# Graph edge sum/max aggregation, node MLP, layer norms, top-two expert FFN

A Trainium2 kernel in raw Bass, and a series of changes to it. Each change is traced through the code, then its result is given.

The kernel normalises node rows, scans the edges in chunks for running sums and maxima, gathers each node's last edge row, and runs a two-layer MLP on the result. A second normalisation, a top-two router, per-slot expert matmuls and a final weighted combine with a third normalisation follow. The five instruction streams in one `nc.Block()` run independently, so every handover goes through a named semaphore raised by `then_inc` or `sem_inc` and awaited by `wait_ge`. Most working tiles exist twice, indexed by `b`, and `in_pairs` unrolls each loop given to it by two so that a wait on a count such as `i + 1` also frees the tile used two steps earlier. `hold` is the wait that also counts into `passed`, and `Steps` counts the marked instructions of one engine so that a later instruction can wait for earlier ones.

## The inputs

The reference program's inputs, by name, type and shape:

~~~text
x: float32 [6250, 256]
src: int32 [100000]
dst: int32 [100000]
edge_attr_96: float32 [100000, 96]
L0_gnn_u: float32 [8, 64]
L0_gnn_W1: float32 [608, 1024]
L0_gnn_b1: float32 [1024]
L0_gnn_W2: float32 [1024, 256]
L0_gnn_b2: float32 [256]
L0_ffn_gate_w: float32 [256, 16]
L0_ffn_gate_b: float32 [16]
L0_ffn_w1: float32 [16, 256, 512]
L0_ffn_b1: float32 [16, 512]
L0_ffn_w2: float32 [16, 512, 256]
L0_ffn_b2: float32 [16, 256]
L0_ffn_gamma: float32 [256]
L0_ffn_beta: float32 [256]
~~~

## The kernel

This version passes the check below. Parts that the changes do not touch are left out, as marked.

~~~python
from contextlib import ExitStack
import concourse.bass as bass
from concourse import mybir
ALU = mybir.AluOpType
ACT = mybir.ActivationFunctionType
AX_X = mybir.AxisListType.X
F32 = mybir.dt.float32
I32 = mybir.dt.int32
U32 = mybir.dt.uint32
P = 128
FMAX = 3.4028234663852886e38
EPS = 1e-5
ROUND = 12582912.0
class Area:
    def __init__(self, mem, lo, hi):
        self.mem, self.at, self.hi = mem, lo, hi
    def take(self, *shape, parts=P, dt=F32):
        n = 1
        for s in shape:
            n *= s
        assert self.at + n <= self.hi, (self.at, n, self.hi)
        ap = self.mem[0:parts, self.at:self.at + n]
        self.at += n + n % 2
        if dt is not F32:
            ap = ap.bitcast(dt)
        if len(shape) > 1:
# ... lines 27 to 30 left out
class Steps:
    def __init__(self, eng, sem, base=0):
        self.eng, self.sem, self.base, self.n = eng, sem, base, 0
    def mark(self, ins):
        ins.then_inc(self.sem, 1)
        self.n += 1
        return self.n
    def wait(self, n=None):
        self.eng.wait_ge(self.sem, self.base + (self.n if n is None else n))
def in_pairs(eng, n, body, ahead=0):
    pairs = (n - ahead) // 2
    with eng.Fori(0, pairs) as g:
        body(g * 2, g, 0)
        body(g * 2 + 1, g, 1)
    for i in range(2 * pairs, n):
        body(i, i // 2, i % 2)
def after(i, g, b, n=1):
    return i + n, g + (b + n) // 2, (b + n) % 2
def gnn_moe_kernel(nc, x, dst, edge_attr, u, gW1, gb1, gW2, gb2, gate_w, gate_b,
                   ew1, eb1, ew2, eb2, gamma, beta, out):
    N, D = x.shape
    E, EF = edge_attr.shape
    GF = u.shape[1]
    HID = gW1.shape[1]
    NX, _, FF = ew1.shape
    NT = 125
    TILES = N // NT
    MACROS = TILES // 2
    M = 2 * NT
    DC, HC, FC = D // P, HID // P, FF // P
    T = 80
    PIECES = E // T
    CHUNKS = -(-PIECES // P)
    FULL = CHUNKS - 1
    LASTP = PIECES - FULL * P
    LEVEL = 2
    LEVELS = CHUNKS // LEVEL
    ROWS = 250
    ROWE = E // ROWS
    SB = 5
    SLOT_TILES = (2 * N - NX) // P + NX
    EW = DC * FF + FC * D
    OB = 5
    EJ = NX * TILES
    HID_U = D + 3 * EF
    LINKS = [(lo, min(lo + 512, CHUNKS * P)) for lo in range(0, CHUNKS * P, 512)]
    assert TILES * NT == N and PIECES * T == E and ROWS * ROWE == E and TILES % SB == 0
    s_sum = nc.dram_tensor("run_sum", [E, EF], F32).ap()
    s_max = nc.dram_tensor("run_max", [E, EF], F32).ap()
    carry = nc.dram_tensor("piece_carry", [PIECES, 2 * EF], F32).ap()
    xln_d = nc.dram_tensor("x_normed", [N, D], F32).ap()
    gnn_d = nc.dram_tensor("gnn_out", [N, D], F32).ap()
    x2_d = nc.dram_tensor("x2_normed", [N, D], F32).ap()
    x1b_d = nc.dram_tensor("x1_plus_beta", [N, D], F32).ap()
    ys_d = nc.dram_tensor("expert_rows", [SLOT_TILES * P, D], F32).ap()
    def by_macro(t):
        return t.rearrange("(i a p) d -> i p a d", a=2, p=NT)
    def by_tile(t):
        return t.rearrange("(i p) d -> i p d", p=NT)
# ... lines 90 to 94 left out
    with ExitStack() as ctx:
        def sem(name):
            return ctx.enter_context(nc.semaphore(name))
        TOTAL = 53200
        KEPT = 5600
        mem = ctx.enter_context(nc.sbuf_tensor("mem", [P, TOTAL], F32))
# ... lines 101 to 123 left out
        IX = k.take(TILES, 2, parts=NT, dt=U32)
        rowU = k.take(TILES, parts=NT, dt=U32)
        row_now = [k.take(1, parts=NT, dt=U32) for _ in range(SB)]
        MV = k.take(TILES, 2, parts=NT)
# ... lines 128 to 138 left out
        WN = [k.take(NX, parts=NT) for _ in range(2)]
# ... lines 140 to 156 left out
        EARLY = (LN2 - X2_END) // EW
# ... lines 158 to 163 left out
        WORK = a.at
        XN = [a.take(2, D, parts=NT) for _ in range(2)]
        GM = [a.take(2, EF, parts=NT) for _ in range(2)]
        GS = [a.take(2, EF, parts=NT) for _ in range(2)]
        GC = [a.take(2, 2 * EF, parts=NT) for _ in range(2)]
        IXn = [a.take(2, 2, parts=NT, dt=U32) for _ in range(2)]
        CS = [a.take(2, EF, parts=NT) for _ in range(2)]
        diff, take_c, take_p = (a.take(2, EF, parts=NT) for _ in range(3))
        RAW = [a.take(2, 2, EF, parts=NT) for _ in range(2)]
        NB = [a.take(2, 3, EF, parts=NT) for _ in range(2)]
        XT = [a.take(DC, M) for _ in range(2)]
        AT = [a.take(3, M, parts=EF) for _ in range(2)]
        H = a.take(HC, M)
        GO = [a.take(2, D, parts=NT) for _ in range(2)]
        WORK_END = a.at
# ... lines 179 to 181 left out
        L = a.take(CHUNKS * P, parts=64)
        CT = [a.take(3, P, parts=64) for _ in range(2)]
        CR = [a.take(2, EF) for _ in range(2)]
# ... lines 185 to 190 left out
        SR = [a.take(ROWE, parts=NT, dt=I32) for _ in range(SB)]
        XS = [a.take(2, D, parts=NT) for _ in range(2)]
        XA = [a.take(2, D, parts=NT) for _ in range(2)]
        XO = [a.take(2, D, parts=NT) for _ in range(2)]
# ... lines 195 to 206 left out
        OL = [a.take(OB, P, parts=NT) for _ in range(2)]
        OH = [a.take(OB, SLOT_TILES, parts=NT) for _ in range(2)]
# ... lines 209 to 212 left out
        XG = [a.take(D) for _ in range(2)]
# ... lines 214 to 216 left out
        YO = [a.take(D) for _ in range(2)]
        ER = [a.take(2, D, parts=NT) for _ in range(2)]
        EX = [a.take(D, parts=NT) for _ in range(2)]
        EB = [a.take(D, parts=NT) for _ in range(2)]
# ... lines 221 to 224 left out
        WT = [a.take(P, parts=NX) for _ in range(2)]
        ps = ctx.enter_context(nc.psum_tensor("ps", [P, 8 * 512], F32))
        def bank(n, lo=0, hi=512, parts=P):
            return ps[0:parts, n * 512 + lo:n * 512 + hi]
# ... lines 229 to 245 left out
        st_car = [sem(f"carry_stored{i}") for i in range(2)]
        chunk_done = sem("chunk_in_dram")
        gathered = [sem(f"gathered{i}") for i in range(2)]
        diffed, picked = sem("diffed"), sem("picked")
        pick_step = sem("pick_step")
        ix_copied, carried, joined, node_rows = sem("ix_copied"), sem("carried"), sem("joined"), sem("node_rows")
        turned, turned_out = sem("turned"), sem("turned_out")
        h_psum, h_ready, g_psum, g_out = sem("h_psum"), sem("h_ready"), sem("g_psum"), sem("g_out")
        go_stored = [sem(f"gnn_rows_stored{i}") for i in range(2)]
        ln_got = [sem(f"norm2_rows_got{i}") for i in range(2)]
        ln_read, ln_step, x1b_ready = sem("norm2_rows_read"), sem("norm2_step"), sem("x1b_ready")
        x1b_stored = [sem(f"x1b_stored{i}") for i in range(2)]
        x1_all, sd2_ready, n2_step = sem("x1_all"), sem("norm2_sd_ready"), sem("norm2_rstd_step")
# ... lines 259 to 265 left out
        xt_psum, xt_ready, h1_psum, h1_ready = sem("xt_psum"), sem("xt_ready"), sem("h1_psum"), sem("h1_ready")
        h2_psum, h2_ready, y_psum, y_ready = sem("h2_psum"), sem("h2_ready"), sem("y_psum"), sem("y_ready")
        yo_stored = [sem(f"expert_rows_stored{i}") for i in range(2)]
        ys_all = sem("expert_rows_all")
        pos_copied, er_read = sem("pos_copied"), sem("combine_rows_read")
        er_got = [sem(f"combine_rows_got{i}") for i in range(2)]
        ex_got = [sem(f"combine_x_got{i}") for i in range(2)]
        ws_now, wt_psum, wt_ready, bias_psum, bias_read = sem("ws_now"), sem("wt_psum"), sem("wt_ready"), sem("bias_psum"), sem("bias_read")
        c_step, c_var, c_sd, c_nm, c_norm, c_last, c_out = (sem(f"combine_{n}") for n in ("step", "var", "sd", "shift", "norm", "last", "out"))
        out_stored = [sem(f"out_stored{i}") for i in range(2)]
        dve_free = sem("dve_done_with_route")
        passed = sem("waits_passed")
        def hold(eng, sem, value):
            eng.wait_ge(sem, value)
            eng.sem_inc(passed, 1)
        def row(ap, parts):
            return ap.rearrange("(o n) -> o n", o=1).to_broadcast([parts, ap.shape[0]])
        def spread(ap, axis, n):
            shape = list(ap.shape)
            shape.insert(axis, n)
            return ap.unsqueeze(axis).to_broadcast(shape)
        block = ctx.enter_context(nc.Block())
        @block.sync
        def _(sp):
# ... lines 290 to 293 left out
            def load_x(i, g, b):
                sp.wait_ge(x_seen, i + 1)
                sp.dma_start(XS[b], by_macro(x)[bass.ds(i, 1)]).then_inc(xs_got[b], 16)
# ... lines 297 to 299 left out
            def edge_chunk(s, g, b):
                parts = LASTP if isinstance(s, int) and s == FULL else P
                sp.wait_ge(sum_scanned, s + 1)
                sp.dma_start(sum_q[bass.ds(s * P, parts)], Sb[0:parts]).then_inc(st_sum, 16)
# ... lines 304 to 315 left out
            def expert_weights(e):
                sp.dma_start(wexp1[:, bass.ds(e, 1)], ew1[bass.ds(e, 1)].rearrange("e (c p) f -> p e c f", p=P)).then_inc(w_loaded, 16)
                sp.dma_start(wexp2[:, bass.ds(e, 1)], ew2[bass.ds(e, 1)].rearrange("e (c p) d -> p e c d", p=P)).then_inc(w_loaded, 16)
            for e in range(EARLY):
                expert_weights(e)
            def norm2_rows(i, g, b):
                sp.wait_ge(ln_read, i + 1)
                sp.dma_start(Lx[b], by_macro(x)[bass.ds(i, 1)]).then_inc(ln_got[b], 16)
                sp.dma_start(Ln[b], by_macro(xln_d)[bass.ds(i, 1)]).then_inc(ln_got[b], 16)
                sp.wait_ge(go_stored[b], (g + 2) * 16)
                sp.dma_start(Lg[b], by_macro(gnn_d)[bass.ds(i, 1)]).then_inc(ln_got[b], 16)
            def norm2_load_and_store(i, g, b):
                if not isinstance(i, int) or i + 1 < MACROS:
                    norm2_rows(*after(i, g, b))
                sp.wait_ge(x1b_ready, i + 1)
                sp.dma_start(by_macro(x1b_d)[bass.ds(i, 1)], Lb[b]).then_inc(x1b_stored[b], 16)
# ... lines 332 to 337 left out
            def store_x2(i, g, b):
                sp.wait_ge(x2_rows, i + 1)
                sp.dma_start(by_macro(x2_d)[bass.ds(i, 1)], X2now[b]).then_inc(x2_st[b], 16)
# ... lines 341 to 346 left out
            def store_y(i, g, b):
                sp.wait_ge(y_ready, i + 3)
                sp.dma_start(ys_d[bass.ds(i * P, P)], YO[b]).then_inc(yo_stored[b], 16)
# ... lines 350 to 353 left out
            def load_combine(i, b):
                sp.dma_start(EX[b], by_tile(x2_d)[bass.ds(i, 1)]).then_inc(ex_got[b], 16)
                sp.dma_start(EB[b], by_tile(x1b_d)[bass.ds(i, 1)]).then_inc(ex_got[b], 16)
            load_combine(0, 0)
            load_combine(1, 1)
            def store_out(i, g, b):
                sp.wait_ge(c_out, i + 1)
                sp.dma_start(by_tile(out)[bass.ds(i, 1)], Y4[b]).then_inc(out_stored[b], 16)
                if not isinstance(i, int) or i + 2 < TILES:
                    load_combine(i + 2, b)
# ... lines 364 to 367 left out
        def _(pool):
# ... lines 369 to 375 left out
            st.mark(pool.memset(epsc, EPS))
            st.mark(pool.iota(numbers, pattern=[[1, P]], base=0, channel_multiplier=0,
                              allow_small_or_imprecise_dtypes=True))
            st.mark(pool.iota(node, pattern=[[NT, TILES]], base=0, channel_multiplier=1,
                              allow_small_or_imprecise_dtypes=True))
            st.wait()
            pool.affine_select(out=ident, in_=ident, compare_op=ALU.not_equal, fill=1.0, base=0,
                               pattern=[[-1, P]], channel_multiplier=1)
            pool.affine_select(out=upper, in_=upper, compare_op=ALU.is_gt, fill=0.0, base=0,
                               pattern=[[1, NT]], channel_multiplier=-1)
            pool.affine_select(out=shift, in_=shift, compare_op=ALU.not_equal, fill=1.0, base=1,
                               pattern=[[-1, NT]], channel_multiplier=1)
            pool.affine_select(out=corner, in_=corner, compare_op=ALU.not_equal, fill=1.0, base=-(NT - 1),
                               pattern=[[-1000, NT]], channel_multiplier=1).then_inc(consts, 1)
            pool.wait_ge(rows_ready, 1)
            with pool.Fori(0, TILES // SB) as g:
                for b in range(SB):
                    hold(pool, row_read, g * SB + b + 1)
                    pool.tensor_copy(row_now[b], rowU[:, bass.ds(g * SB + b, 1)]).then_inc(row_copied, 1)
                    hold(pool, row_copied, g * SB + b + 1)
                    pool.indirect_dma_start(out=SR[b], out_offset=None, in_=dst2,
                                            in_offset=bass.IndirectOffsetOnAxis(row_now[b], 0)).then_inc(row_got[b], 16)
            pool.wait_ge(index_ready, 1)
            pool.wait_ge(setup_done, 2)
            def gather(i, g, b):
                level = pool.value_load(gatei[0:1, bass.ds(i, 1)], min_val=1, max_val=LEVELS)
                hold(pool, turned, i + 1)
                pool.tensor_copy(IXn[b], IX[:, bass.ds(2 * i, 2), :]).then_inc(ix_copied, 1)
                pool.wait_ge(ix_copied, i + 1)
                hold(pool, chunk_done, level * LEVEL)
                for lv in range(1, LEVELS + 1):
                    edges, pieces = min(E, lv * LEVEL * P * T), min(PIECES, lv * LEVEL * P)
                    with pool.If(level == lv):
                        for a in range(2):
                            last, before = (bass.IndirectOffsetOnAxis(IXn[b][:, a, n:n + 1], 0) for n in range(2))
                            pool.indirect_dma_start(out=GM[b][:, a, :], out_offset=None, in_=s_max[0:edges], in_offset=last).then_inc(gathered[b], 16)
                            pool.indirect_dma_start(out=GS[b][:, a, :], out_offset=None, in_=s_sum[0:edges], in_offset=last).then_inc(gathered[b], 16)
                            pool.indirect_dma_start(out=GC[b][:, a, :], out_offset=None, in_=carry[0:pieces], in_offset=before).then_inc(gathered[b], 16)
                pool.dma_start(XN[b], by_macro(xln_d)[bass.ds(i, 1)]).then_inc(gathered[b], 16)
            def join(i, g, b):
                before = GC[b][:, :, EF:2 * EF]
                pool.wait_ge(gathered[b], (g + 1) * 7 * 16)
                pool.wait_ge(joined, i + 1)
                pool.tensor_tensor(diff, before, GM[b], ALU.subtract).then_inc(diffed, 1)
                pool.wait_ge(carried, i + 1)
# ... lines 421 to 423 left out
                pool.wait_ge(picked, i + 1)
                pool.tensor_tensor(RAW[b][:, :, 1, :], take_c, take_p, ALU.add).then_inc(joined, 1)
            def gather_and_join(i, g, b):
                gather(i, g, b)
                join(i, g, b)
            pool.sem_inc(joined, 1)
            in_pairs(pool, MACROS, gather_and_join)
            pool.wait_ge(x2_stored, 1)
            pool.wait_ge(slots_ready, 1)
            pool.wait_ge(dve_free, 1)
            def slot_rows(i, g, b):
                hold(pool, xt_psum, i + 1)
                pool.tensor_copy(slot_now[b], slotU[:, bass.ds(i, 1)]).then_inc(slot_copied, 1)
                hold(pool, slot_copied, i + 1)
                pool.indirect_dma_start(out=XG[b], out_offset=None, in_=x2_d,
                                        in_offset=bass.IndirectOffsetOnAxis(slot_now[b], 0)).then_inc(xg_got[b], 16)
            in_pairs(pool, SLOT_TILES, slot_rows)
            pool.wait_ge(ys_all, 1)
            def expert_rows(i, g, b):
                hold(pool, er_read, i + 1)
                pool.tensor_copy(pos_now[b], posU[:, :, bass.ds(i, 1)].rearrange("p k o -> p (k o)")).then_inc(pos_copied, 1)
                hold(pool, pos_copied, i + 1)
                for kk in range(2):
                    pool.indirect_dma_start(out=ER[b][:, kk, :], out_offset=None, in_=ys_d,
                                            in_offset=bass.IndirectOffsetOnAxis(pos_now[b][:, kk:kk + 1], 0)).then_inc(er_got[b], 16)
            in_pairs(pool, TILES, expert_rows)
        @block.scalar
        def _(act):
            def param(dst_ap, src, slow=False):
                act.dma_start(dst_ap, src, allow_slow_non_contiguous=slow).then_inc(ld_par, 16)
            param(W1u, gW1[HID_U:HID_U + GF, :])
# ... lines 455 to 466 left out
            for sm in (xo_stored[0], xo_stored[1], go_stored[0], go_stored[1]):
                act.sem_inc(sm, 16)
            for b in range(2):
                act.dma_start(XA[b], by_macro(x)[b:b + 1]).then_inc(xa_got[b], 16)
            act.wait_ge(var_ready, 1)
            act.activation(sdv, MV[:, :, 1], ACT.Sqrt, bias=epsc[0:NT]).then_inc(sd_ready, 1)
            act.wait_ge(rstd_ready, 1)
            def norm1(i, g, b):
                act.wait_ge(xa_got[b], (g + 1) * 16)
                act.wait_ge(xo_stored[b], (g + 1) * 16)
                for a in range(2):
                    act.activation(XO[b][:, a, :], XA[b][:, a, :], ACT.Identity, bias=nmr[:, bass.ds(2 * i + a, 1)],
                                   scale=rstd[:, bass.ds(2 * i + a, 1)]).then_inc(xo_ready, 1)
                act.wait_ge(xo_ready, 2 * i + 2)
                act.dma_start(by_macro(xln_d)[bass.ds(i, 1)], XO[b]).then_inc(xo_stored[b], 16)
                if not isinstance(i, int) or i + 2 < MACROS:
                    act.dma_start(XA[b], by_macro(x)[bass.ds(i + 2, 1)]).then_inc(xa_got[b], 16)
            in_pairs(act, MACROS, norm1, ahead=2)
            act.wait_ge(xo_stored[0], (MACROS - MACROS // 2 + 1) * 16)
            act.wait_ge(xo_stored[1], (MACROS // 2 + 1) * 16)
            act.sem_inc(setup_done, 1)
            def carry_in(i, g, b):
                act.wait_ge(gathered[b], (g + 1) * 7 * 16)
                for a in range(2):
                    act.activation(CS[b][:, a, :], GC[b][:, a, 0:EF], ACT.Identity, scale=cp[:, bass.ds(2 * i + a, 1)])
                hold(act, diffed, i + 1)
                for a in range(2):
                    act.activation(take_p[:, a, :], diff[:, a, :], ACT.Sign, scale=cp[:, bass.ds(2 * i + a, 1)]).then_inc(pick_step, 1)
                act.wait_ge(pick_step, 3 * i + 2)
                act.activation(take_c, take_p, ACT.Relu).then_inc(pick_step, 1)
                act.wait_ge(pick_step, 3 * i + 3)
                act.activation(take_p, take_c, ACT.Identity, bias=ones[0:NT, 0:1], scale=-1.0).then_inc(carried, 1)
            def mask_rows(i, g, b):
                act.wait_ge(joined, i + 2)
                for a in range(2):
                    j = bass.ds(2 * i + a, 1)
                    act.activation(NB[b][:, a, 0:2, :], RAW[b][:, a, :, :], ACT.Identity, scale=has[:, j])
                    ins = act.activation(NB[b][:, a, 2, :], RAW[b][:, a, 0, :], ACT.Identity, scale=rch[:, j])
                ins.then_inc(node_rows, 1)
            def take_turned(i, g, b):
                act.wait_ge(turned, i + 3)
                act.activation(XT[b], bank(0, 0, DC * M).rearrange("p (c n) -> p c n", c=DC), ACT.Identity)
                act.activation(AT[b][:, 0:2, :], bank(1, 0, 2 * M, EF).rearrange("p (s n) -> p s n", s=2), ACT.Identity)
                act.activation(AT[b][:, 2, :], bank(2, 0, M, EF), ACT.Identity).then_inc(turned_out, 1)
            def relu(i, g, hc):
                act.wait_ge(h_psum, i * HC + hc + 1)
                if hc == 0:
                    act.wait_ge(g_psum, 2 * i + 2)
                act.activation(H[:, hc, :], bank(3 + hc % 2, 0, M), ACT.Relu, bias=cbias[:, hc:hc + 1]).then_inc(h_ready, 1)
# ... lines 516 to 539 left out
            def take_x2(i, g, b):
                act.wait_ge(x2_turned, i + 3)
                act.wait_ge(logits, i + 1)
                act.activation(x2T[b], bank(b, 0, DC * M).rearrange("p (c n) -> p c n", c=DC), ACT.Identity).then_inc(x2_out, 1)
            in_pairs(act, MACROS, take_x2)
            act.wait_ge(gap_ready, 1)
            act.activation(v0[:, 1, :], v0[:, 0, :], ACT.Exp).then_inc(e_gap, 1)
            act.wait_ge(texp_ready, 1)
            def expert_relu(i, g, b):
                e = act.value_load(texp[0:1, bass.ds(i, 1)], min_val=0, max_val=NX - 1)
                act.wait_ge(h2_psum, i + 1)
                act.wait_ge(y_psum, i + 1)
                for c in range(FC):
                    ins = act.activation(hT[b][:, c, :], bank(4 + b, c * P, (c + 1) * P), ACT.Relu,
                                         bias=eb1c[:, bass.ds(e, 1), c])
                ins.then_inc(h2_ready, 1)
            in_pairs(act, SLOT_TILES, expert_relu)
# ... lines 557 to 566 left out
        def _(pe):
            for sm, n in ((turned, 2), (turned_out, 1), (h_ready, 2), (g_psum, 2), (g_out, 1), (logits, 2), (x2_out, 2),
                          (hot_used, 2), (x2_turned, 2), (xt_psum, 2), (xt_ready, 2), (h1_ready, 2), (h2_ready, 2), (y_psum, 2), (y_ready, 2),
                          (bias_read, 2), (wt_psum, 2)):
                pe.sem_inc(sm, n)
            pe.wait_ge(consts, 1)
            pe.wait_ge(heads_f, 1)
            pe.matmul(bank(0, 0, ROWS, NT), ones[0:1, 0:NT], rowF, start=True, stop=True).then_inc(bc_firsts, 1)
# ... lines 575 to 583 left out
            pe.matmul(bank(5, 0, TILES, NT), shift, endn, start=True, stop=False)
            pe.matmul(bank(5, 1, TILES, NT), corner, endn[:, 0:TILES - 1], start=False, stop=True).then_inc(starts_psum, 1)
            pe.wait_ge(index_ready, 1)
            pe.wait_ge(cbias_ready, 1)
            def turn(i, g, b):
                pe.wait_ge(node_rows, i + 1)
                pe.wait_ge(turned_out, i + 1)
                for a in range(2):
                    for c in range(DC):
                        pe.transpose(bank(0, c * M + a * NT, c * M + (a + 1) * NT), XN[b][:, a, c * P:(c + 1) * P], ident[0:NT, 0:NT])
                    for s in range(3):
                        ins = pe.transpose(bank(1 + s // 2, s % 2 * M + a * NT, s % 2 * M + (a + 1) * NT, EF), NB[b][:, a, s, :], ident[0:NT, 0:NT])
                ins.then_inc(turned, 1)
            def layer1(i, g, b):
                pe.wait_ge(turned_out, i + 2)
# ... lines 599 to 606 left out
            def layer2(i, g, b):
                pe.wait_ge(h_ready, i * HC + HC + 2)
                pe.wait_ge(g_out, i + 1)
                for a in range(2):
                    for hc in range(HC):
                        ins = pe.matmul(bank(5 + a, 0, D, NT), H[:, hc, a * NT:(a + 1) * NT], W2[:, hc, :], start=(hc == 0), stop=(hc == HC - 1))
                    ins.then_inc(g_psum, 1)
            def gnn_step(i, g, b):
                layer1(i, g, b)
                if not isinstance(i, int) or i + 1 < MACROS:
                    turn(*after(i, g, b))
                layer2(i, g, b)
# ... lines 619 to 621 left out
            def turn_x2(i, g, b):
                pe.wait_ge(x2_rows, i + 1)
                pe.wait_ge(x2_out, i + 1)
                for a in range(2):
                    for c in range(DC):
                        ins = pe.transpose(bank(b, c * M + a * NT, c * M + (a + 1) * NT), X2now[b][:, a, c * P:(c + 1) * P], ident[0:NT, 0:NT])
                ins.then_inc(x2_turned, 1)
# ... lines 629 to 647 left out
            for kk in range(2):
                def place(n, g, b, kk=kk):
                    pe.wait_ge(oh_ready, n + 1 + kk * (TILES // OB))
                    for m in range(OB):
                        ins = pe.matmul(slots, OL[b][:, m, :], OH[b][:, m, :], start=False, stop=False)
                    ins.then_inc(hot_used, 1)
                in_pairs(pe, TILES // OB, place)
            pe.matmul(slots, zeros[0:NT, 0:P], ones[0:NT, 0:SLOT_TILES], start=False, stop=True).then_inc(slots_psum, 1)
            pe.wait_ge(slots_ready, 1)
            pe.wait_ge(texp_ready, 1)
            pe.wait_ge(w_loaded, 2 * NX * 16)
            def turn_slots(i, g, b):
                pe.wait_ge(xg_got[b], (g + 1) * 16)
                pe.wait_ge(xt_ready, i + 1)
                for c in range(DC):
                    ins = pe.transpose(bank(b, c * P, (c + 1) * P), XG[b][:, c * P:(c + 1) * P], ident)
                ins.then_inc(xt_psum, 1)
            def weights(i, at):
                e = pe.value_load(texp[0:1, bass.ds(i, 1)], min_val=0, max_val=NX - 1)
                return lambda off, n: mem[:, bass.ds(e * EW + (X2_END + at + off), n)]
            def expert1(i, g, b):
                w = weights(i, 0)
                pe.wait_ge(xt_ready, i + 3)
                pe.wait_ge(h1_ready, i + 1)
                for c in range(DC):
                    ins = pe.matmul(bank(2 + b), XgT[b][:, c, :], w(c * FF, FF), start=(c == 0), stop=(c == DC - 1))
                ins.then_inc(h1_psum, 1)
            def turn_hidden(i, g, b):
                pe.wait_ge(h1_ready, i + 3)
                pe.wait_ge(h2_ready, i + 1)
                for c in range(FC):
                    ins = pe.transpose(bank(4 + b, c * P, (c + 1) * P), hraw[b][:, c * P:(c + 1) * P], ident)
                ins.then_inc(h2_psum, 1)
            def expert2(i, g, b):
                w = weights(i, DC * FF)
                pe.wait_ge(h2_ready, i + 3)
                pe.wait_ge(y_ready, i + 1)
                for c in range(FC):
                    ins = pe.matmul(bank(6 + b, 0, D), hT[b][:, c, :], w(c * D, D), start=(c == 0), stop=(c == FC - 1))
                ins.then_inc(y_psum, 1)
            def expert_step(i, g, b):
                turn_hidden(i, g, b)
                if not isinstance(i, int) or i + 1 < SLOT_TILES:
                    expert1(*after(i, g, b))
                if not isinstance(i, int) or i + 2 < SLOT_TILES:
                    turn_slots(*after(i, g, b, 2))
                expert2(i, g, b)
# ... lines 695 to 700 left out
            def bias_rows(i, g, b):
                pe.wait_ge(ws_now, i + 1)
                pe.wait_ge(bias_read, i + 1)
                pe.transpose(bank(b, 0, NT, NX), WN[b], ident[0:NT, 0:NT]).then_inc(wt_psum, 1)
                pe.wait_ge(wt_ready, i + 1)
                pe.matmul(bank(2 + b, 0, D, NT), WT[b][:, 0:NT], eb2r, start=True, stop=True).then_inc(bias_psum, 1)
            in_pairs(pe, TILES, bias_rows)
        @block.vector
        def _(dve):
            for sm, n in ((row_read, SB), (x_seen, 2), (ln_read, 2), (er_read, 2), (c_last, 2)):
                dve.sem_inc(sm, n)
            for sm in (x1b_stored[0], x1b_stored[1], yo_stored[0], yo_stored[1], out_stored[0], out_stored[1],
                       x2_st[0], x2_st[1], st_sum):
                dve.sem_inc(sm, 16)
            st = Steps(dve, dve_setup)
            def op(ins, then=None):
                st.mark(ins)
                st.wait()
            st.mark(dve.memset(Lrow, 0.0))
            dve.wait_ge(ld_dst, 4 * 16)
            dve.tensor_copy(rowF, rowI).then_inc(heads_f, 1)
            st.mark(dve.tensor_copy(tailF, tailI))
            st.wait()
            dve.tensor_tensor(Lrow[:, 1:PIECES], tailF[:, 1:PIECES], tailF[:, 0:PIECES - 1], ALU.is_equal).then_inc(tails_f, 1)
            dve.wait_ge(consts, 1)
            dve.wait_ge(bc_firsts, 1)
            dve.sem_inc(dve_search, 1)
            with dve.Fori(0, TILES) as j:
                dve.wait_ge(dve_search, j + 1)
# ... lines 730 to 734 left out
            dve.tensor_copy(rowU, firsts).then_inc(rows_ready, 1)
            def stats(i, g, b):
                s1 = Steps(dve, stats_step, i * 5)
                dve.wait_ge(xs_got[b], (g + 1) * 16)
                for a in range(2):
                    s1.mark(dve.bn_stats(stat[2 * b + a], XS[b][:, a, :]))
                hold(dve, stats_step, i * 5 + s1.n)
                for a in range(2):
                    s1.mark(dve.bn_aggr(mvt2[b][:, a, :], stat[2 * b + a]))
                s1.wait()
                s1.mark(dve.tensor_copy(MV[:, bass.ds(2 * i, 2), :], mvt2[b]))
                dve.sem_inc(x_seen, 1)
                assert s1.n == 5
            in_pairs(dve, MACROS, stats)
            dve.wait_ge(stats_step, MACROS * 5)
            dve.sem_inc(var_ready, 1)
            with dve.Fori(0, TILES // SB) as g:
                for b in range(SB):
                    dve.wait_ge(row_got[b], (g + 1) * 16)
                    dve.wait_ge(row_read, g * SB + b + SB)
                    dve.scalar_tensor_tensor(out=junk, in0=SR[b], scalar=node[:, bass.ds(g * SB + b, 1)],
                                             in1=ones[0:NT], op0=ALU.is_le, op1=ALU.mult,
                                             accum_out=inrow[:, bass.ds(g * SB + b, 1)]).then_inc(row_read, 1)
            dve.wait_ge(row_read, TILES + SB)
            dve.scalar_tensor_tensor(out=endn, in0=firsts, scalar=float(ROWE), in1=inrow, op0=ALU.mult, op1=ALU.add).then_inc(ends_ready, 1)
            dve.wait_ge(sd_ready, 1)
            op(dve.reciprocal(rstd, sdv))
            op(dve.scalar_tensor_tensor(out=nmr, in0=MV[:, :, 0], scalar=-1.0, in1=rstd, op0=ALU.mult, op1=ALU.mult))
            dve.sem_inc(rstd_ready, 1)
            dve.wait_ge(starts_psum, 1)
            op(dve.tensor_copy(startn, bank(5, 0, TILES, NT)))
            op(dve.tensor_tensor(tA, endn, startn, ALU.subtract))
            op(dve.tensor_scalar(has, tA, 1.0, None, ALU.min))
            op(dve.tensor_scalar(tA, tA, 1.0, None, ALU.max))
            op(dve.reciprocal(tB, tA))
            op(dve.tensor_tensor(rch, tB, has, ALU.mult))
            op(dve.tensor_scalar(tA, endn, 1.0, 0.0, ALU.subtract, ALU.max))
            op(dve.tensor_copy(IX[:, :, 0], tA))
            op(dve.tensor_scalar(tB, tA, 1.0 / T, -0.5 + 0.5 / T, ALU.mult, ALU.add))
            op(dve.tensor_scalar(tB, tB, ROUND, None, ALU.add))
            op(dve.tensor_scalar(tB, tB, ROUND, None, ALU.subtract))
            op(dve.tensor_scalar(tA, tB, 1.0, 0.0, ALU.subtract, ALU.max))
            op(dve.tensor_copy(IX[:, :, 1], tA))
            op(dve.tensor_scalar(tB, tB, float(T), None, ALU.mult))
            op(dve.tensor_tensor(cp, startn, tB, ALU.is_lt))
            op(dve.tensor_scalar(cb, cp, 1.0, FMAX, ALU.subtract, ALU.mult))
            op(dve.memset(gatef, float(LEVELS)))
            op(dve.tensor_scalar(gatef[:, 0:MACROS - 1], startn[0:1, 2:TILES:2], 1.0, 0.0, ALU.subtract, ALU.max))
            op(dve.tensor_scalar(gatef[:, 0:MACROS - 1], gatef[:, 0:MACROS - 1], 1.0 / (T * P * LEVEL), 0.5 + 0.5 / (T * P * LEVEL), ALU.mult, ALU.add))
            op(dve.tensor_scalar(gatef, gatef, ROUND, None, ALU.add))
            op(dve.tensor_scalar(gatef, gatef, ROUND, None, ALU.subtract))
            op(dve.tensor_copy(gatei, gatef))
            dve.sem_inc(index_ready, 1)
            dve.wait_ge(cbias_psum, 1)
            dve.tensor_tensor(cbias, bank(4, 0, HC), b1col, ALU.add).then_inc(cbias_ready, 1)
            dve.wait_ge(bc_tails, 1)
            for n, (lo, hi) in enumerate(LINKS):
                st.mark(dve.tensor_copy(L[:, lo:hi], bank(1 + n, 0, hi - lo, 64)))
            st.wait()
            dve.sem_inc(setup_done, 1)
            op(dve.tensor_scalar(L[32:64], L[32:64], 2.0, -1.0, ALU.mult, ALU.add))
            op(dve.tensor_scalar(L[32:64], L[32:64], FMAX, None, ALU.mult))
            op(dve.memset(Kk, 1.0))
            op(dve.tensor_tensor(Kk[:, 0:FULL, 1:T], Dst[:, 0:FULL, 1:T], Dst[:, 0:FULL, 0:T - 1], ALU.is_equal))
            op(dve.tensor_tensor(Kk[0:LASTP, FULL, 1:T], Dst[0:LASTP, FULL, 1:T], Dst[0:LASTP, FULL, 0:T - 1], ALU.is_equal))
            op(dve.tensor_scalar(Kx, Kk, 2.0, -1.0, ALU.mult, ALU.add))
            op(dve.tensor_scalar(Kx, Kx, FMAX, None, ALU.mult))
            op(dve.memset(CT[1][0:32], 0.0))
            op(dve.memset(CT[1][32:64], -FMAX))
            def edges(s, g, b):
                parts = LASTP if isinstance(s, int) and s == FULL else P
                now = bass.ds(s, 1)
                dve.wait_ge(e_got[b], (g + 1) * 16)
# ... lines 808 to 819 left out
                for n, rows in enumerate((Sb, Eb[b])):
                    for q in range(4):
                        s1.mark(dve.transpose(CT[b][32 * n:32 * n + 32, :, 32 * q:32 * q + 32],
                                              rows[32 * q:32 * q + 32, T - 1, :].rearrange("p (b c) -> p b c", b=3)))
                s1.wait()
                for n, (mask, o0, o1) in enumerate(((L[0:32], ALU.mult, ALU.add), (L[32:64], ALU.min, ALU.max))):
                    for r in range(3):
                        s1.mark(dve.tensor_tensor_scan(out=CT[b][32 * n:32 * n + 32, r, :], data0=mask[:, bass.ds(s * P, P)], data1=CT[b][32 * n:32 * n + 32, r, :],
                                                       initial=CT[1 - b][32 * n:32 * n + 32, r, P - 1:P], op0=o0, op1=o1))
                s1.wait()
                for n in range(2):
                    for q in range(4):
                        s1.mark(dve.transpose(CR[b][32 * q:32 * q + 32, n, :].rearrange("p (b c) -> p b c", b=3),
                                              CT[b][32 * n:32 * n + 32, :, 32 * q:32 * q + 32]))
                s1.wait()
                assert s1.n == 22
                dve.sem_inc(carry_ready, 1)
            in_pairs(dve, CHUNKS, edges, ahead=2)
            def norm2(i, g, b):
                s1 = Steps(dve, ln_step, i * 9)
                two = bass.ds(2 * i, 2)
                dve.wait_ge(ln_got[b], (g + 1) * 48)
                dve.wait_ge(x1b_stored[b], (g + 1) * 16)
                s1.mark(dve.tensor_tensor(Lg[b], Lg[b], b2bc, ALU.add))
                s1.wait()
                s1.mark(dve.tensor_tensor(Lg[b], Lg[b], Ln[b], ALU.add))
                s1.wait()
                s1.mark(dve.tensor_tensor(Lg[b], Lg[b], Lx[b], ALU.add))
                s1.wait()
                s1.mark(dve.tensor_copy(X2[:, two, :], Lg[b]))
                for a in range(2):
                    s1.mark(dve.bn_stats(stat[2 * b + a], Lg[b][:, a, :]))
                dve.tensor_tensor(Lb[b], Lg[b], betabc, ALU.add).then_inc(x1b_ready, 1)
                dve.wait_ge(x1b_ready, i + 1)
                hold(dve, ln_step, i * 9 + s1.n)
                dve.sem_inc(ln_read, 1)
                for a in range(2):
                    s1.mark(dve.bn_aggr(mvt2[b][:, a, :], stat[2 * b + a]))
                s1.wait()
                s1.mark(dve.tensor_copy(MV[:, two, :], mvt2[b]))
                assert s1.n == 9
            dve.wait_ge(chunk_done, CHUNKS)
            in_pairs(dve, MACROS, norm2)
            dve.wait_ge(ln_step, MACROS * 9)
            dve.sem_inc(x1_all, 1)
            dve.wait_ge(sd2_ready, 1)
            op(dve.reciprocal(rstd, sdv))
            def norm2_rows(i, g, b):
                dve.wait_ge(x2_turned, i + 1)
                dve.wait_ge(x2_st[b], (g + 1) * 16)
                for a in range(2):
                    j = bass.ds(2 * i + a, 1)
                    ins = dve.tensor_scalar(X2now[b][:, a, :], X2[:, j, :], MV[:, j, 0], rstd[:, j], ALU.subtract, ALU.mult)
                ins.then_inc(x2_rows, 1)
            in_pairs(dve, MACROS, norm2_rows)
            def each_tile(v):
                return spread(v, 1, TILES)
            def each_expert(v):
                return spread(v, 2, NX)
            dve.wait_ge(x2_rows, MACROS)
            for e in range(NX):
                st.mark(dve.memset(ioe[:, :, e:e + 1], float(NX - e)))
            st.mark(dve.memset(keepm, 1.0))
            st.wait()
            op(dve.memset(keepm[:, :, 0:1], 0.0))
            dve.wait_ge(logits, MACROS + 2)
            op(dve.tensor_tensor(Lo, ps[0:NT, 2 * 512:2 * 512 + EJ].rearrange("p (j e) -> p j e", e=NX), each_tile(gbbc), ALU.add))
            def top(O, at):
                op(dve.tensor_reduce(at, Lo, AX_X, ALU.max))
                op(dve.tensor_tensor(Rk, Lo, each_expert(at), ALU.is_equal))
                op(dve.tensor_tensor(Rk, Rk, ioe, ALU.mult))
                op(dve.tensor_reduce(tA, Rk, AX_X, ALU.max))
                op(dve.tensor_tensor(O, Rk, each_expert(tA), ALU.is_equal))
# ... lines 893 to 947 left out
            def take_slots(i, g, b):
                dve.wait_ge(xt_psum, i + 3)
                dve.tensor_copy(XgT[b].rearrange("p c n -> p (c n)"), bank(b, 0, DC * P)).then_inc(xt_ready, 1)
            def take_hidden(i, g, b):
                dve.wait_ge(h1_psum, i + 1)
                dve.tensor_copy(hraw[b], bank(2 + b)).then_inc(h1_ready, 1)
            def take_y(i, g, b):
                dve.wait_ge(y_psum, i + 3)
                dve.wait_ge(yo_stored[b], (g + 1) * 16)
                dve.tensor_copy(YO[b], bank(6 + b, 0, D)).then_inc(y_ready, 1)
            def expert_step(i, g, b):
                if not isinstance(i, int) or i + 1 < SLOT_TILES:
                    take_hidden(*after(i, g, b))
                if not isinstance(i, int) or i + 2 < SLOT_TILES:
                    take_slots(*after(i, g, b, 2))
                take_y(i, g, b)
# ... lines 964 to 967 left out
            def combine(i, g, b):
                j = bass.ds(i, 1)
                s1 = Steps(dve, c_step, i * 7)
                dve.wait_ge(wt_psum, i + 1)
                dve.tensor_copy(WN[b], Ws[:, j, :]).then_inc(ws_now, 1)
# ... lines 973 to 975 left out
                s1.mark(dve.tensor_tensor(Y1[b], bank(2 + b, 0, D, NT), EX[b], ALU.add))
                s1.wait()
                dve.sem_inc(bias_read, 1)
                s1.mark(dve.scalar_tensor_tensor(out=Y1[b], in0=ER[b][:, 0, :], scalar=wsel[:, 0, j], in1=Y1[b], op0=ALU.mult, op1=ALU.add))
                s1.wait()
                s1.mark(dve.scalar_tensor_tensor(out=Y2[b], in0=ER[b][:, 1, :], scalar=wsel[:, 1, j], in1=Y1[b], op0=ALU.mult, op1=ALU.add))
                s1.wait()
                dve.sem_inc(er_read, 1)
                s1.mark(dve.bn_stats(stat[b], Y2[b]))
                hold(dve, c_step, i * 7 + s1.n)
                s1.mark(dve.bn_aggr(mvt[b], stat[b]))
                s1.wait()
                dve.sem_inc(c_var, 1)
                dve.wait_ge(c_sd, i + 1)
                s1.mark(dve.reciprocal(rs2[b], sd2[b]))
                s1.wait()
                s1.mark(dve.scalar_tensor_tensor(out=nm2[b], in0=mvt[b][:, 0:1], scalar=-1.0, in1=rs2[b], op0=ALU.mult, op1=ALU.mult))
                s1.wait()
                dve.sem_inc(c_nm, 1)
                assert s1.n == 7
            def finish(i, g, b):
                dve.wait_ge(c_norm, i + 1)
                dve.wait_ge(out_stored[b], (g + 1) * 16)
                dve.tensor_tensor(Y4[b], Y3[b], gammabc, ALU.mult).then_inc(c_last, 1)
                dve.wait_ge(c_last, i + 3)
                dve.tensor_tensor(Y4[b], Y4[b], EB[b], ALU.add).then_inc(c_out, 1)
            def combine_step(i, g, b):
                if not isinstance(i, int) or i + 1 < TILES:
                    combine(*after(i, g, b))
                finish(i, g, b)
            combine(0, 0, 0)
            in_pairs(dve, TILES, combine_step, ahead=1)
_INS = ['x', 'dst', 'edge_attr_96', 'L0_gnn_u', 'L0_gnn_W1', 'L0_gnn_b1', 'L0_gnn_W2', 'L0_gnn_b2', 'L0_ffn_gate_w',
        'L0_ffn_gate_b', 'L0_ffn_w1', 'L0_ffn_b1', 'L0_ffn_w2', 'L0_ffn_b2', 'L0_ffn_gamma', 'L0_ffn_beta']
_OUTS = [((6250, 256), 'float32')]
def kernel(**inputs):
# ... lines 1012 to 1017 left out
    for name in _INS:
        a = _np.ascontiguousarray(inputs[name])
        arrays[f"in_{name}_dram"] = a
        args.append(nc.dram_tensor(f"in_{name}_dram", a.shape, _mybir.dt.from_np(a.dtype), kind="ExternalInput").ap())
    for i, (shape, dtype) in enumerate(_OUTS):
        dt = _mybir.dt.from_np(_np.dtype(dtype))
        args.append(nc.dram_tensor(f"out_{i}_dram", shape, dt, kind="ExternalOutput").ap())
# ... lines 1025 to 1029 left out
~~~

## The check

Each version is built for the chip and then run in the instruction-level simulator with its race detector on. The run must end, and the outputs must be finite and agree with the reference within bounds. A version can fail by a data race (a PSUM bank conflict among them), a semaphore race, a deadlock, NaN or inf, wrong values, a read of memory that it has not written, or a refusal by the build. The simulator fills memory that was never written with NaN and refuses most reads of bytes that still belong to an earlier tile.

## Change 1, to the kernel above

~~~diff
--- before.py
+++ after.py
@@ -399,10 +399,10 @@
             pool.wait_ge(setup_done, 2)
             def gather(i, g, b):
                 level = pool.value_load(gatei[0:1, bass.ds(i, 1)], min_val=1, max_val=LEVELS)
-                hold(pool, turned, i + 1)
+                hold(pool, chunk_done, level * LEVEL)
+                pool.wait_ge(turned, i + 1)
                 pool.tensor_copy(IXn[b], IX[:, bass.ds(2 * i, 2), :]).then_inc(ix_copied, 1)
-                pool.wait_ge(ix_copied, i + 1)
-                hold(pool, chunk_done, level * LEVEL)
+                hold(pool, ix_copied, i + 1)
                 for lv in range(1, LEVELS + 1):
                     edges, pieces = min(E, lv * LEVEL * P * T), min(PIECES, lv * LEVEL * P)
                     with pool.If(level == lv):
@@ -497,7 +497,7 @@
                 act.wait_ge(pick_step, 3 * i + 3)
                 act.activation(take_p, take_c, ACT.Identity, bias=ones[0:NT, 0:1], scale=-1.0).then_inc(carried, 1)
             def mask_rows(i, g, b):
-                act.wait_ge(joined, i + 2)
+                hold(act, joined, i + 2)
                 for a in range(2):
                     j = bass.ds(2 * i + a, 1)
                     act.activation(NB[b][:, a, 0:2, :], RAW[b][:, a, :, :], ACT.Identity, scale=has[:, j])
~~~

The change moves the `chunk_done` wait in `gather` ahead of the `turned` wait, swaps which waits there use `hold`, and uses `hold` for `joined` in `mask_rows`. Two things are to be checked: whether `chunk_done` can reach `level * LEVEL` without the index copy and gathers now behind it, and whether the `turned` and `ix_copied` waits still order every rewrite and read of `IXn[b]`.

`level` is at most `LEVELS`, which is `CHUNKS // LEVEL`, so `level * LEVEL` never exceeds `CHUNKS`, the count that `dve.wait_ge(chunk_done, CHUNKS)` also asks for. The gathers of step `i` stood behind the `chunk_done` wait before. What moves behind it is the copy into `IXn[b]`, which feeds those same gathers, and the wait on `turned`, which needs the transposes of step `i - 2`, whose joined rows Pool has already produced. Nothing new is withheld from the producers of `chunk_done`.

The copy for step `i` still follows `pool.wait_ge(turned, i + 1)`; with 2 preloaded, that means step `i - 2` has been turned. The earlier readers of `IXn[b]` are the gathers of step `i - 2`, and `join` of that step waited for all `(g + 1) * 7 * 16` increments. `hold(pool, ix_copied, i + 1)` counts the copy of step `i` before any gather reads its offsets. In `mask_rows`, `joined` holds 1 at the start, so `i + 2` covers the join of step `i` as before. Every rewrite and read is ordered.

Verdict: it passes the check.

Result: the version passed the check.

## Change 2, on top of change 1

~~~diff
--- before.py
+++ after.py
@@ -35,8 +35,8 @@
         ins.then_inc(self.sem, 1)
         self.n += 1
         return self.n
-    def wait(self, n=None):
-        self.eng.wait_ge(self.sem, self.base + (self.n if n is None else n))
+    def wait(self, n=None, alone=False):
+        (hold if alone else type(self.eng).wait_ge)(*((self.eng, self.sem, self.base + (self.n if n is None else n))))
 def in_pairs(eng, n, body, ahead=0):
     pairs = (n - ahead) // 2
     with eng.Fori(0, pairs) as g:
@@ -44,6 +44,9 @@
         body(g * 2 + 1, g, 1)
     for i in range(2 * pairs, n):
         body(i, i // 2, i % 2)
+def hold(eng, sem, value):
+    eng.wait_ge(sem, 1)
+    eng.wait_ge(sem, value)
 def after(i, g, b, n=1):
     return i + n, g + (b + n) // 2, (b + n) % 2
 def gnn_moe_kernel(nc, x, dst, edge_attr, u, gW1, gb1, gW2, gb2, gate_w, gate_b,
@@ -274,10 +277,6 @@
         c_step, c_var, c_sd, c_nm, c_norm, c_last, c_out = (sem(f"combine_{n}") for n in ("step", "var", "sd", "shift", "norm", "last", "out"))
         out_stored = [sem(f"out_stored{i}") for i in range(2)]
         dve_free = sem("dve_done_with_route")
-        passed = sem("waits_passed")
-        def hold(eng, sem, value):
-            eng.wait_ge(sem, value)
-            eng.sem_inc(passed, 1)
         def row(ap, parts):
             return ap.rearrange("(o n) -> o n", o=1).to_broadcast([parts, ap.shape[0]])
         def spread(ap, axis, n):
@@ -472,7 +471,7 @@
             act.activation(sdv, MV[:, :, 1], ACT.Sqrt, bias=epsc[0:NT]).then_inc(sd_ready, 1)
             act.wait_ge(rstd_ready, 1)
             def norm1(i, g, b):
-                act.wait_ge(xa_got[b], (g + 1) * 16)
+                hold(act, xa_got[b], (g + 1) * 16)
                 act.wait_ge(xo_stored[b], (g + 1) * 16)
                 for a in range(2):
                     act.activation(XO[b][:, a, :], XA[b][:, a, :], ACT.Identity, bias=nmr[:, bass.ds(2 * i + a, 1)],
@@ -486,7 +485,7 @@
             act.wait_ge(xo_stored[1], (MACROS // 2 + 1) * 16)
             act.sem_inc(setup_done, 1)
             def carry_in(i, g, b):
-                act.wait_ge(gathered[b], (g + 1) * 7 * 16)
+                hold(act, gathered[b], (g + 1) * 7 * 16)
                 for a in range(2):
                     act.activation(CS[b][:, a, :], GC[b][:, a, 0:EF], ACT.Identity, scale=cp[:, bass.ds(2 * i + a, 1)])
                 hold(act, diffed, i + 1)
@@ -738,9 +737,10 @@
                 dve.wait_ge(xs_got[b], (g + 1) * 16)
                 for a in range(2):
                     s1.mark(dve.bn_stats(stat[2 * b + a], XS[b][:, a, :]))
-                hold(dve, stats_step, i * 5 + s1.n)
-                for a in range(2):
-                    s1.mark(dve.bn_aggr(mvt2[b][:, a, :], stat[2 * b + a]))
+                s1.wait()
+                for a in range(2):
+                    ins = dve.bn_aggr(mvt2[b][:, a, :], stat[2 * b + a])
+                    s1.mark(ins)
                 s1.wait()
                 s1.mark(dve.tensor_copy(MV[:, bass.ds(2 * i, 2), :], mvt2[b]))
                 dve.sem_inc(x_seen, 1)
~~~

The change makes `hold` a module-level pair of waits on one semaphore, drops `passed`, routes `Steps.wait` through the engine's class, and swaps holds and waits in `norm1`, `carry_in` and `stats`. Two things are to be checked: whether `type(self.eng).wait_ge` issues the same wait as the bound method, and whether `s1.wait()` in `stats` keeps `bn_aggr` behind both writes of `stat`.

With `alone=False`, `Steps.wait` calls `type(self.eng).wait_ge` with `self.eng` as first argument, then `self.sem` and the count: the bound call's own arguments. In `stats`, two `bn_stats` marks make `s1.n` 2, so `s1.wait()` asks `stats_step` for `i * 5 + 2`, the value the hold asked for. Both places hold.

What decides is `eng.wait_ge(sem, 1)` inside `hold`, now used in `norm1`. At `g` 0 and `b` 0 the scalar engine waits for `xa_got[0]` to reach 1, while the load of `XA[0]` raises it by 16. The Trainium skill's page "DMA: Bandwidth & Descriptors" says such a DMA runs on the largest number of engines, up to 16, that divides the slowest dimension of both its sides, so 5 for 125 partitions, and the sequencer writes the remaining 11 increments at once. A wait for 1 can pass before the load has landed, which is a semaphore race.

`carry_in` has the same fault on `gathered[b]`, but Pool issues those gathers behind `pool.wait_ge(setup_done, 2)`, which needs the scalar engine's increment after `norm1`. The next line of `hold` waits for the full count, so a chip's activations would be safe; the check's rule is broken.

Verdict: it fails with a semaphore race.

Result: the version failed with a semaphore race.

~~~text
SemaphoreRace: Activation (I-5068) waits for semaphore $131 xa_got0 >= 1, which can be met part-way through Activation (I-1116) (incremented it to 16): on hardware the wait may pass before all of it has landed.
~~~

## Change 3, on top of change 1

~~~diff
--- before.py
+++ after.py
@@ -35,8 +35,8 @@
         ins.then_inc(self.sem, 1)
         self.n += 1
         return self.n
-    def wait(self, n=None):
-        self.eng.wait_ge(self.sem, self.base + (self.n if n is None else n))
+    def wait(self, n=None, alone=False):
+        (hold if alone else type(self.eng).wait_ge)(*((self.eng, self.sem, self.base + (self.n if n is None else n))))
 def in_pairs(eng, n, body, ahead=0):
     pairs = (n - ahead) // 2
     with eng.Fori(0, pairs) as g:
@@ -44,6 +44,9 @@
         body(g * 2 + 1, g, 1)
     for i in range(2 * pairs, n):
         body(i, i // 2, i % 2)
+def hold(eng, sem, value):
+    eng.wait_ge(sem, 1)
+    eng.wait_ge(sem, value)
 def after(i, g, b, n=1):
     return i + n, g + (b + n) // 2, (b + n) % 2
 def gnn_moe_kernel(nc, x, dst, edge_attr, u, gW1, gb1, gW2, gb2, gate_w, gate_b,
@@ -274,10 +277,6 @@
         c_step, c_var, c_sd, c_nm, c_norm, c_last, c_out = (sem(f"combine_{n}") for n in ("step", "var", "sd", "shift", "norm", "last", "out"))
         out_stored = [sem(f"out_stored{i}") for i in range(2)]
         dve_free = sem("dve_done_with_route")
-        passed = sem("waits_passed")
-        def hold(eng, sem, value):
-            eng.wait_ge(sem, value)
-            eng.sem_inc(passed, 1)
         def row(ap, parts):
             return ap.rearrange("(o n) -> o n", o=1).to_broadcast([parts, ap.shape[0]])
         def spread(ap, axis, n):
@@ -472,7 +471,7 @@
             act.activation(sdv, MV[:, :, 1], ACT.Sqrt, bias=epsc[0:NT]).then_inc(sd_ready, 1)
             act.wait_ge(rstd_ready, 1)
             def norm1(i, g, b):
-                act.wait_ge(xa_got[b], (g + 1) * 16)
+                hold(act, xa_got[b], (g + 1) * 16)
                 act.wait_ge(xo_stored[b], (g + 1) * 16)
                 for a in range(2):
                     act.activation(XO[b][:, a, :], XA[b][:, a, :], ACT.Identity, bias=nmr[:, bass.ds(2 * i + a, 1)],
@@ -486,7 +485,7 @@
             act.wait_ge(xo_stored[1], (MACROS // 2 + 1) * 16)
             act.sem_inc(setup_done, 1)
             def carry_in(i, g, b):
-                act.wait_ge(gathered[b], (g + 1) * 7 * 16)
+                hold(act, gathered[b], (g + 1) * 7 * 16)
                 for a in range(2):
                     act.activation(CS[b][:, a, :], GC[b][:, a, 0:EF], ACT.Identity, scale=cp[:, bass.ds(2 * i + a, 1)])
                 hold(act, diffed, i + 1)
@@ -547,7 +546,7 @@
             act.wait_ge(texp_ready, 1)
             def expert_relu(i, g, b):
                 e = act.value_load(texp[0:1, bass.ds(i, 1)], min_val=0, max_val=NX - 1)
-                act.wait_ge(h2_psum, i + 1)
+                hold(act, h2_psum, i + 1)
                 act.wait_ge(y_psum, i + 1)
                 for c in range(FC):
                     ins = act.activation(hT[b][:, c, :], bank(4 + b, c * P, (c + 1) * P), ACT.Relu,
@@ -738,9 +737,10 @@
                 dve.wait_ge(xs_got[b], (g + 1) * 16)
                 for a in range(2):
                     s1.mark(dve.bn_stats(stat[2 * b + a], XS[b][:, a, :]))
-                hold(dve, stats_step, i * 5 + s1.n)
-                for a in range(2):
-                    s1.mark(dve.bn_aggr(mvt2[b][:, a, :], stat[2 * b + a]))
+                s1.wait()
+                for a in range(2):
+                    ins = dve.bn_aggr(mvt2[b][:, a, :], stat[2 * b + a])
+                    s1.mark(ins)
                 s1.wait()
                 s1.mark(dve.tensor_copy(MV[:, bass.ds(2 * i, 2), :], mvt2[b]))
                 dve.sem_inc(x_seen, 1)
@@ -851,7 +851,7 @@
                     s1.mark(dve.bn_stats(stat[2 * b + a], Lg[b][:, a, :]))
                 dve.tensor_tensor(Lb[b], Lg[b], betabc, ALU.add).then_inc(x1b_ready, 1)
                 dve.wait_ge(x1b_ready, i + 1)
-                hold(dve, ln_step, i * 9 + s1.n)
+                s1.wait()
                 dve.sem_inc(ln_read, 1)
                 for a in range(2):
                     s1.mark(dve.bn_aggr(mvt2[b][:, a, :], stat[2 * b + a]))
@@ -982,7 +982,7 @@
                 s1.wait()
                 dve.sem_inc(er_read, 1)
                 s1.mark(dve.bn_stats(stat[b], Y2[b]))
-                hold(dve, c_step, i * 7 + s1.n)
+                s1.wait()
                 s1.mark(dve.bn_aggr(mvt[b], stat[b]))
                 s1.wait()
                 dve.sem_inc(c_var, 1)
~~~

The change makes `hold` a module-level double wait without `passed`, calls `wait_ge` through the engine's class in `Steps.wait`, adds holds on the scalar engine, and uses `s1.wait()` before each `bn_aggr`. Two things are to be checked: whether `s1.wait()` in `stats`, `norm2` and `combine` waits for the count covering every `bn_stats` write, and whether every value passed to `hold` is at least 1.

`stats` has two marks before its wait, so it asks for `i * 5 + 2`. `norm2` has three `tensor_tensor` marks, a `tensor_copy` and two `bn_stats`, so `i * 9 + 6`. `combine` calls `s1.wait()` directly after marking its one `bn_stats`, with `s1.n` including it. Each count covers every `bn_stats` write and equals the removed hold's value.

The values given to `hold` are `i + 1`, `i + 2`, `g * SB + b + 1`, `level * LEVEL` with `level` from 1, `(g + 1) * 16` and `(g + 1) * 7 * 16`: all at least 1. So the first wait, for 1, is never above the second. For engine-raised semaphores, such as `h2_psum`, each increment is one whole instruction. `xa_got[b]` is different: a load of `XA[b]` adds 16 through increments that arrive apart. In the first step of `norm1`, `eng.wait_ge(sem, 1)` on `xa_got[0]` can pass part-way through that load, a semaphore race. `gathered[b]` repeats it later, since Pool issues those gathers only after `norm1` has finished. The full wait comes next, so a chip would not be harmed; the check refuses the partial wait.

Verdict: it fails with a semaphore race.

Result: the version failed with a semaphore race.

~~~text
SemaphoreRace: Activation (I-5064) waits for semaphore $131 xa_got0 >= 1, which can be met part-way through Activation (I-1116) (incremented it to 16): on hardware the wait may pass before all of it has landed.
~~~

## Change 4, on top of change 1

This one passes the check and is taken as given; later changes start from it.

~~~diff
--- before.py
+++ after.py
@@ -472,7 +472,7 @@
             act.activation(sdv, MV[:, :, 1], ACT.Sqrt, bias=epsc[0:NT]).then_inc(sd_ready, 1)
             act.wait_ge(rstd_ready, 1)
             def norm1(i, g, b):
-                act.wait_ge(xa_got[b], (g + 1) * 16)
+                hold(act, xa_got[b], (g + 1) * 16)
                 act.wait_ge(xo_stored[b], (g + 1) * 16)
                 for a in range(2):
                     act.activation(XO[b][:, a, :], XA[b][:, a, :], ACT.Identity, bias=nmr[:, bass.ds(2 * i + a, 1)],
@@ -486,7 +486,7 @@
             act.wait_ge(xo_stored[1], (MACROS // 2 + 1) * 16)
             act.sem_inc(setup_done, 1)
             def carry_in(i, g, b):
-                act.wait_ge(gathered[b], (g + 1) * 7 * 16)
+                hold(act, gathered[b], (g + 1) * 7 * 16)
                 for a in range(2):
                     act.activation(CS[b][:, a, :], GC[b][:, a, 0:EF], ACT.Identity, scale=cp[:, bass.ds(2 * i + a, 1)])
                 hold(act, diffed, i + 1)
@@ -547,7 +547,7 @@
             act.wait_ge(texp_ready, 1)
             def expert_relu(i, g, b):
                 e = act.value_load(texp[0:1, bass.ds(i, 1)], min_val=0, max_val=NX - 1)
-                act.wait_ge(h2_psum, i + 1)
+                hold(act, h2_psum, i + 1)
                 act.wait_ge(y_psum, i + 1)
                 for c in range(FC):
                     ins = act.activation(hT[b][:, c, :], bank(4 + b, c * P, (c + 1) * P), ACT.Relu,
~~~

## Change 5, on top of change 4

~~~diff
--- before.py
+++ after.py
@@ -274,10 +274,9 @@
         c_step, c_var, c_sd, c_nm, c_norm, c_last, c_out = (sem(f"combine_{n}") for n in ("step", "var", "sd", "shift", "norm", "last", "out"))
         out_stored = [sem(f"out_stored{i}") for i in range(2)]
         dve_free = sem("dve_done_with_route")
-        passed = sem("waits_passed")
         def hold(eng, sem, value):
+            eng.wait_ge(consts, 1)
             eng.wait_ge(sem, value)
-            eng.sem_inc(passed, 1)
         def row(ap, parts):
             return ap.rearrange("(o n) -> o n", o=1).to_broadcast([parts, ap.shape[0]])
         def spread(ap, axis, n):
~~~

The change removes `passed` and redefines `hold` as a wait for `consts` to reach 1 followed by the requested wait, for all callers including the scalar engine's. Two things are to be checked: whether each guarded instruction, such as the activations after `gathered[b]` and `h2_psum`, stays behind its producer without the trailing increment, and whether `consts` is raised before any engine needs to leave `hold`.

In `carry_in`, `gathered[b]` receives six gathers and one load of `XN[b]` per step, 16 each, and `hold` still ends with a wait for `(g + 1) * 7 * 16` in front of the first activation. In `expert_relu`, `hold` ends with `h2_psum` at `i + 1`, raised by the last transpose of `turn_hidden`, and the `y_psum` wait follows. In `norm1` `hold` ends with the full `(g + 1) * 16` on `xa_got[b]`. The deleted increment came after these waits and raised another semaphore, so removing it opens no gap between a producer and its guarded instruction.

`consts` gets its 1 from Pool's last `affine_select`, a single engine instruction, so a wait for 1 cannot be met part-way. Pool issues it before `pool.wait_ge(rows_ready, 1)` and thus before its first `hold`. The vector engine has its own `dve.wait_ge(consts, 1)` ahead of `stats`. The scalar engine enters `norm1` behind `act.wait_ge(var_ready, 1)`, and `var_ready` is raised by the vector engine after that same wait. Each engine finds `consts` already at 1 when it enters `hold`.

Verdict: it passes the check.

Result: the version passed the check.
